# Preparation reordered around the first weights, block-diagonal operand built on the Vector engine, cross-term additions batched, smaller memsets and a later group-copy point

A Trainium2 kernel in raw Bass, reviewed for correctness before it was run.

## The reference

~~~python
import numpy as np
import jax
import jax.numpy as jnp
def _softmax(x, axis=-1):
    return jax.nn.softmax(x, axis=axis)
def _gelu(x):
    return jax.nn.gelu(x, approximate=True)
def _silu(x):
    return jax.nn.silu(x)
def _sigmoid(x):
    return jax.nn.sigmoid(x)
def _layernorm(x, axis=-1, eps=1e-05):
    m = jnp.mean(x, axis=axis, keepdims=True)
    v = jnp.var(x, axis=axis, keepdims=True)
    return (x - m) / jnp.sqrt(v + eps)
def _scatter_add(tgt, idx, src, axis=0):
    return tgt.at[idx].add(src)
def _segment_sum(src, seg, n):
    return jax.ops.segment_sum(src, seg, n)
kernel_name = 'mk_dlrm_tower_d1_rec_r8_67a9bd'
def setup_inputs(seed: int=0):
    np.random.seed(seed)
    _w = jnp.asarray
    def _rec_inputs():
        import jax
        import jax.numpy as jnp
        _tk = jax.random.key(seed)
        dense_ctx = jax.random.normal(jax.random.fold_in(_tk, 190), (512, 16), jnp.float32)
        ids = jnp.stack([jax.random.randint(jax.random.fold_in(_tk, 200 + f), (512,), 0, v, jnp.int32) for f, v in enumerate([1250, 1000, 12500, 12500, 125000, 1000, 125000, 12500, 125000, 1000, 1250, 12500, 12500, 1000, 1000, 125000, 125000, 1250, 125000, 1000, 12500, 1250, 12500, 12500, 1250, 1000])], axis=1)
        tbl_0 = 0.05 * jax.random.normal(jax.random.fold_in(_tk, 500 + 0), (1250, 32), jnp.float32)
        tbl_1 = 0.05 * jax.random.normal(jax.random.fold_in(_tk, 500 + 1), (1000, 32), jnp.float32)
        tbl_2 = 0.05 * jax.random.normal(jax.random.fold_in(_tk, 500 + 2), (12500, 32), jnp.float32)
        tbl_3 = 0.05 * jax.random.normal(jax.random.fold_in(_tk, 500 + 3), (12500, 32), jnp.float32)
        tbl_4 = 0.05 * jax.random.normal(jax.random.fold_in(_tk, 500 + 4), (125000, 32), jnp.float32)
        tbl_5 = 0.05 * jax.random.normal(jax.random.fold_in(_tk, 500 + 5), (1000, 32), jnp.float32)
        tbl_6 = 0.05 * jax.random.normal(jax.random.fold_in(_tk, 500 + 6), (125000, 32), jnp.float32)
        tbl_7 = 0.05 * jax.random.normal(jax.random.fold_in(_tk, 500 + 7), (12500, 32), jnp.float32)
        tbl_8 = 0.05 * jax.random.normal(jax.random.fold_in(_tk, 500 + 8), (125000, 32), jnp.float32)
        tbl_9 = 0.05 * jax.random.normal(jax.random.fold_in(_tk, 500 + 9), (1000, 32), jnp.float32)
        tbl_10 = 0.05 * jax.random.normal(jax.random.fold_in(_tk, 500 + 10), (1250, 32), jnp.float32)
        tbl_11 = 0.05 * jax.random.normal(jax.random.fold_in(_tk, 500 + 11), (12500, 32), jnp.float32)
        tbl_12 = 0.05 * jax.random.normal(jax.random.fold_in(_tk, 500 + 12), (12500, 32), jnp.float32)
        tbl_13 = 0.05 * jax.random.normal(jax.random.fold_in(_tk, 500 + 13), (1000, 32), jnp.float32)
        tbl_14 = 0.05 * jax.random.normal(jax.random.fold_in(_tk, 500 + 14), (1000, 32), jnp.float32)
        tbl_15 = 0.05 * jax.random.normal(jax.random.fold_in(_tk, 500 + 15), (125000, 32), jnp.float32)
        tbl_16 = 0.05 * jax.random.normal(jax.random.fold_in(_tk, 500 + 16), (125000, 32), jnp.float32)
        tbl_17 = 0.05 * jax.random.normal(jax.random.fold_in(_tk, 500 + 17), (1250, 32), jnp.float32)
        tbl_18 = 0.05 * jax.random.normal(jax.random.fold_in(_tk, 500 + 18), (125000, 32), jnp.float32)
        tbl_19 = 0.05 * jax.random.normal(jax.random.fold_in(_tk, 500 + 19), (1000, 32), jnp.float32)
        tbl_20 = 0.05 * jax.random.normal(jax.random.fold_in(_tk, 500 + 20), (12500, 32), jnp.float32)
        tbl_21 = 0.05 * jax.random.normal(jax.random.fold_in(_tk, 500 + 21), (1250, 32), jnp.float32)
        tbl_22 = 0.05 * jax.random.normal(jax.random.fold_in(_tk, 500 + 22), (12500, 32), jnp.float32)
        tbl_23 = 0.05 * jax.random.normal(jax.random.fold_in(_tk, 500 + 23), (12500, 32), jnp.float32)
        tbl_24 = 0.05 * jax.random.normal(jax.random.fold_in(_tk, 500 + 24), (1250, 32), jnp.float32)
        tbl_25 = 0.05 * jax.random.normal(jax.random.fold_in(_tk, 500 + 25), (1000, 32), jnp.float32)
        _rk = jax.random.fold_in(_tk, 7)
        W_top1 = 0.0606339 * jax.random.normal(jax.random.fold_in(_tk, 801), (272, 512), jnp.float32)
        W_top2 = 0.0441942 * jax.random.normal(jax.random.fold_in(_tk, 802), (512, 256), jnp.float32)
        W_top3 = 0.0625 * jax.random.normal(jax.random.fold_in(_tk, 803), (256, 1), jnp.float32)
        b_top1 = jnp.zeros((512,), jnp.float32)
        b_top2 = jnp.zeros((256,), jnp.float32)
        return (dense_ctx, ids, tbl_0, tbl_1, tbl_2, tbl_3, tbl_4, tbl_5, tbl_6, tbl_7, tbl_8, tbl_9, tbl_10, tbl_11, tbl_12, tbl_13, tbl_14, tbl_15, tbl_16, tbl_17, tbl_18, tbl_19, tbl_20, tbl_21, tbl_22, tbl_23, tbl_24, tbl_25, W_top1, b_top1, W_top2, b_top2, W_top3)
    dense_ctx, ids, tbl_0, tbl_1, tbl_2, tbl_3, tbl_4, tbl_5, tbl_6, tbl_7, tbl_8, tbl_9, tbl_10, tbl_11, tbl_12, tbl_13, tbl_14, tbl_15, tbl_16, tbl_17, tbl_18, tbl_19, tbl_20, tbl_21, tbl_22, tbl_23, tbl_24, tbl_25, W_top1, b_top1, W_top2, b_top2, W_top3 = _rec_inputs()
    def _L0_rec_setup():
        import jax, jax.numpy as jnp
        import numpy as np
        M_FIELDS = 26
        H1 = 128
        H2 = 128
        BATCH = 256
        EMB_K = 32
        def _cin_layer(x_prev, x0, W, b):
            return jnp.einsum('bik,bjk,hij->bhk', x_prev, x0, W) + b[None, :, None]
        key = jax.random.key(seed)
        k0, k1, k2, k3, k4 = jax.random.split(key, 5)
        inputs = jax.random.normal(k0, (BATCH, M_FIELDS, EMB_K), dtype=jnp.float32)
        W1 = jax.random.normal(k1, (H1, M_FIELDS, M_FIELDS), dtype=jnp.float32) * 0.05
        b1 = jax.random.normal(k2, (H1,), dtype=jnp.float32) * 0.05
        W2 = jax.random.normal(k3, (H2, H1, M_FIELDS), dtype=jnp.float32) * 0.05
        b2 = jax.random.normal(k4, (H2,), dtype=jnp.float32) * 0.05
        return {'inputs': inputs, 'W1': W1, 'b1': b1, 'W2': W2, 'b2': b2}
    _L0_rec_all = _L0_rec_setup()
    _L0_rec_in = {k: v for k, v in _L0_rec_all.items() if k in ('W1', 'b1', 'W2', 'b2')}
    del _L0_rec_all
    return {'dense_ctx': dense_ctx, 'ids': ids, 'tbl_0': tbl_0, 'tbl_1': tbl_1, 'tbl_2': tbl_2, 'tbl_3': tbl_3, 'tbl_4': tbl_4, 'tbl_5': tbl_5, 'tbl_6': tbl_6, 'tbl_7': tbl_7, 'tbl_8': tbl_8, 'tbl_9': tbl_9, 'tbl_10': tbl_10, 'tbl_11': tbl_11, 'tbl_12': tbl_12, 'tbl_13': tbl_13, 'tbl_14': tbl_14, 'tbl_15': tbl_15, 'tbl_16': tbl_16, 'tbl_17': tbl_17, 'tbl_18': tbl_18, 'tbl_19': tbl_19, 'tbl_20': tbl_20, 'tbl_21': tbl_21, 'tbl_22': tbl_22, 'tbl_23': tbl_23, 'tbl_24': tbl_24, 'tbl_25': tbl_25, 'W_top1': W_top1, 'b_top1': b_top1, 'W_top2': W_top2, 'b_top2': b_top2, 'W_top3': W_top3, 'L0_rec_W1': _L0_rec_in['W1'], 'L0_rec_b1': _L0_rec_in['b1'], 'L0_rec_W2': _L0_rec_in['W2'], 'L0_rec_b2': _L0_rec_in['b2']}
def reference(dense_ctx, ids, tbl_0, tbl_1, tbl_2, tbl_3, tbl_4, tbl_5, tbl_6, tbl_7, tbl_8, tbl_9, tbl_10, tbl_11, tbl_12, tbl_13, tbl_14, tbl_15, tbl_16, tbl_17, tbl_18, tbl_19, tbl_20, tbl_21, tbl_22, tbl_23, tbl_24, tbl_25, W_top1, b_top1, W_top2, b_top2, W_top3, L0_rec_W1, L0_rec_b1, L0_rec_W2, L0_rec_b2):
    import jax
    import jax.numpy as jnp
    def _L0_rec_ref(inputs, W1, b1, W2, b2):
        import jax, jax.numpy as jnp
        import numpy as np
        M_FIELDS = 26
        H1 = 128
        H2 = 128
        BATCH = 256
        EMB_K = 32
        def _cin_layer(x_prev, x0, W, b):
            return jnp.einsum('bik,bjk,hij->bhk', x_prev, x0, W) + b[None, :, None]
        x1 = _cin_layer(inputs, inputs, W1, b1)
        x2 = _cin_layer(x1, inputs, W2, b2)
        res = jnp.concatenate([x1, x2], axis=1)
        return jnp.sum(res, axis=-1)
    e = jnp.stack([tbl_0[ids[:, 0]], tbl_1[ids[:, 1]], tbl_2[ids[:, 2]], tbl_3[ids[:, 3]], tbl_4[ids[:, 4]], tbl_5[ids[:, 5]], tbl_6[ids[:, 6]], tbl_7[ids[:, 7]], tbl_8[ids[:, 8]], tbl_9[ids[:, 9]], tbl_10[ids[:, 10]], tbl_11[ids[:, 11]], tbl_12[ids[:, 12]], tbl_13[ids[:, 13]], tbl_14[ids[:, 14]], tbl_15[ids[:, 15]], tbl_16[ids[:, 16]], tbl_17[ids[:, 17]], tbl_18[ids[:, 18]], tbl_19[ids[:, 19]], tbl_20[ids[:, 20]], tbl_21[ids[:, 21]], tbl_22[ids[:, 22]], tbl_23[ids[:, 23]], tbl_24[ids[:, 24]], tbl_25[ids[:, 25]]], axis=1)
    z = _L0_rec_ref(e, L0_rec_W1, L0_rec_b1, L0_rec_W2, L0_rec_b2)
    z = z.reshape(z.shape[0], -1)
    h = jnp.concatenate([z, dense_ctx], axis=1)
    h = jnp.maximum(h @ W_top1 + b_top1, 0.0)
    h = jnp.maximum(h @ W_top2 + b_top2, 0.0)
    y = h @ W_top3
    return y
_drawn_inputs = setup_inputs
def setup_inputs(seed=0):
    import zlib
    import numpy as np
    out = dict(_drawn_inputs(seed))
    spreads = {'b_top1': (0.0, 2.0), 'b_top2': (0.0, 0.8)}
    factors = {'tbl_0': 8.0,
     'tbl_1': 8.0,
     'tbl_2': 8.0,
     'tbl_3': 8.0,
     'tbl_4': 8.0,
     'tbl_5': 8.0,
     'tbl_6': 8.0,
     'tbl_7': 8.0,
     'tbl_8': 8.0,
     'tbl_9': 8.0,
     'tbl_10': 8.0,
     'tbl_11': 8.0,
     'tbl_12': 8.0,
     'tbl_13': 8.0,
     'tbl_14': 8.0,
     'tbl_15': 8.0,
     'tbl_16': 8.0,
     'tbl_17': 8.0,
     'tbl_18': 8.0,
     'tbl_19': 8.0,
     'tbl_20': 8.0,
     'tbl_21': 7.843,
     'tbl_22': 8.0,
     'tbl_23': 8.0,
     'tbl_24': 8.0,
     'tbl_25': 8.0,
     'L0_rec_W1': 7.989,
     'L0_rec_W2': 4.2,
     'dense_ctx': 5.94}
    for name, (base, spread) in spreads.items():
        noise = np.random.default_rng([zlib.crc32(name.encode()), seed]).standard_normal(out[name].shape)
        drawn = base * np.exp(spread * noise) if base else spread * noise
        out[name] = jnp.asarray(drawn.astype(out[name].dtype))
    for name, factor in factors.items():
        out[name] = (out[name] * factor).astype(out[name].dtype)
    return out
~~~

## The kernel before

This version passed the check below.

~~~python
import concourse.bass as bass
from concourse import mybir
from contextlib import ExitStack
def dlrm_cin_tower(nc, x, out):
    fp32 = mybir.dt.float32
    i32 = mybir.dt.int32
    ALU = mybir.AluOpType
    ACT = mybir.ActivationFunctionType
    P = 128
    B, F = x["ids"].shape
    K = x["tbl_0"].shape[1]
    H = x["L0_rec_W1"].shape[0]
    DC = x["dense_ctx"].shape[1]
    O1 = x["W_top2"].shape[0]
    O2 = x["W_top3"].shape[0]
    T = B // P
    Q = P // K
    NG = P // Q
    HF = F // 2
    OFF = HF * (HF - 1) // 2
    NP = HF + OFF
    ONE = OFF
    EF = NP + 1
    MA = EF + F
    PB = MA
    NS = MA + NP
    DB = NP + 1
    DX = DB + NP
    ND = DX + HF * HF
    GP = 4
    NB = NG // GP
    RING = 4
    JG = -(-F // 4)
    W_AT_ONCE = 4
    C1, C2 = O1 // P, O2 // P
    PARTS = [0, HF, F - 6, F - 2, F]
    NPART = len(PARTS) - 1
    MC = HF - HF // 2
    def off(n):
        return OFF - n * (n + 1) // 2
    def run(n, half):
        return off(n), OFF - off(n) + 1 - half + n + 1
    def moved_to(n, half):
        return (MA, NP)[half] if n == 0 else 0
    ROWS = (NP + 1, NP)
    TALL = (MA + run(0, 0)[1], NP + run(0, 1)[1])
    SQ = (ONE + 1, OFF)
    COLS = HF + MC
    ctx = ExitStack()
    with ctx:
        def sb(name, shape, dt=fp32):
            return ctx.enter_context(nc.sbuf_tensor(name, shape, dt))
        def sem(name):
            return ctx.enter_context(nc.semaphore(name))
        idx = sb("idx", [P, T, F], i32)
        E = sb("E", [P, T, F, K])
        late = sb("late", [P, NS * NG + 2 * JG * P + 2 * (2 + C1 + C2) * P])
        taken = [0]
        def part(n):
            taken[0] += n * P
            return late[:, taken[0] - n * P:taken[0]].rearrange("p (n b) -> p n b", b=P)
        D = late[:, 0:F * ND].rearrange("p (j n) -> p j n", n=ND)
        PT1 = late[:, 0:NS * NG].rearrange("p (s g) -> p s g", g=NG)
        taken[0] = NS * NG
        PT = [sb("PT0", [P, NS, NG]), PT1]
        BD = [sb(f"BD{i}", [P, NG, Q * F]) for i in range(2)]
        CA = [sb(f"CA{i}", [P, F, P]) for i in range(2)]
        CB = [sb(f"CB{i}", [P, F, P]) for i in range(2)]
        G4 = [part(JG) for i in range(2)]
        w1 = sb("w1", [H, F, F])
        w2 = CA[1][:, :, :].rearrange("p a b -> p (a b)").rearrange("p (m j) -> p m j", j=F)
        w2T = CB[1]
        VP = []
        for rows in TALL:
            at = sum(v.shape[1] * v.shape[2] for v in VP)
            VP.append(CA[1][:, :, :].rearrange("p a b -> p (a b)")[:, at:at + HF * rows].rearrange(
                "p (j n) -> p j n", n=rows))
        PS = CB[1][:, :, :].rearrange("p a b -> p (a b)")[:, 0:HF ** 3].rearrange("p (j y x) -> p j y x", y=HF, x=HF)
        S = sb("S", [H, ND])
        V = [sb("VA", [TALL[0], COLS, H]), sb("VB", [TALL[1], COLS, H])]
        W1G = sb("W1G", [4 * F, JG, H])
        ident = sb("ident", [P, P])
        wt1 = sb("wt1", [P, 2, O1])
        wt1d = sb("wt1d", [DC, O1])
        wt2 = sb("wt2", [P, C1, O2])
        wt3 = sb("wt3", [P, C2])
        bt1 = sb("bt1", [P, C1])
        bt2 = sb("bt2", [P, C2])
        b12 = sb("b12", [P, 2])
        b12k = sb("b12k", [P, 2])
        dn = sb("dn", [P, T, DC])
        dT = sb("dT", [DC, T, P])
        z = [part(2) for i in range(2)]
        h1 = [part(C1) for i in range(2)]
        h2 = [part(C2) for i in range(2)]
        y = sb("y", [1, T, P])
        bank = [ctx.enter_context(nc.psum_tensor(f"bank{i}", [P, 512], fp32)) for i in range(8)]
        ids_in, w1_in, w2_in, b12_in, b1_in = sem("ids_in"), sem("w1_in"), sem("w2_in"), sem("b12_in"), sem("b1_in")
        top_in, dn_in = sem("top_in"), sem("dn_in")
        gathered = [[sem(f"gathered{t}_{p}") for p in range(len(PARTS) - 1)] for t in range(T)]
        ident_zero, ident_ok = sem("ident_zero"), sem("ident_ok")
        b12k_ok = sem("b12k_ok")
        s_ready = sem("s_ready")
        bd_zero = sem("bd_zero")
        prep_ps = sem("prep_ps")
        prep_sb = sem("prep_sb")
        cross_ok = sem("cross_ok")
        inner_ok = sem("inner_ok")
        chain = sem("chain")
        e_ok = sem("e_ok")
        bd_ok = sem("bd_ok")
        pair_ok = sem("pair_ok")
        c_ps = sem("c_ps")
        c_sb = sem("c_sb")
        g_in = [sem(f"g_in{i}") for i in range(2)]
        m_in = [[sem(f"m_in{h}_{i}") for i in range(2)] for h in range(2)]
        f_done = sem("f_done")
        z_ok = sem("z_ok")
        l1_ps, l1_ok = sem("l1_ps"), sem("l1_ok")
        l2_ps, l2_ok = sem("l2_ps"), sem("l2_ok")
        l3_ps, y_ok, y_out = sem("l3_ps"), sem("y_ok"), sem("y_out")
        prep = ([("w2T", j) for j in range(0, F, W_AT_ONCE)] + [("d", 0)] + [("D", j) for j in range(F)]
                + [("w1", s) for s in range(0, JG, W_AT_ONCE)])
        late_cross = [(h, c) for h in range(2) for c in range(0, HF, W_AT_ONCE)]
        late_inner = [(h, c) for h in range(2) for c in list(range(HF, COLS - 1, W_AT_ONCE)) + [COLS - 1]]
        N_CROSS = len(prep) + len(late_cross)
        N_ALL = N_CROSS + len(late_inner)
        N_W2T = -(-F // W_AT_ONCE)
        UNITS = 2 * NB
        MOVES = HF // 2
        def prep_bank(n):
            return bank[4 + n % RING] if n < N_CROSS else bank[6 + n % 2]
        def prep_free(n):
            return n - (RING if n < N_CROSS else 2) + 1
        def late_cols(c):
            return min(W_AT_ONCE, (HF if c < HF else COLS - 1 if c < COLS - 1 else COLS) - c)
        def late_rows(h, c):
            return TALL[h] if c == COLS - 1 else ROWS[h]
        def g_rows(s):
            return min(4, F - 4 * s)
        block = ctx.enter_context(nc.Block())
        @block.sync
        def _(sp):
            sp.dma_start(idx[:, :, :], x["ids"].rearrange("(t p) f -> p t f", p=P)).then_inc(ids_in, 16)
            sp.dma_start(w2[:, :, :], x["L0_rec_W2"][:, :, :]).then_inc(w2_in, 16)
            sp.dma_start(w1[:, :, :], x["L0_rec_W1"][:, :, :]).then_inc(w1_in, 16)
            b1c = x["L0_rec_b1"].rearrange("(h o) -> h o", o=1)
            b2c = x["L0_rec_b2"].rearrange("(h o) -> h o", o=1)
            sp.dma_start(S[:, ONE:ONE + 1], b1c).then_inc(b1_in, 16)
            sp.dma_start(b12[:, 0:1], b1c).then_inc(b12_in, 16)
            sp.dma_start(b12[:, 1:2], b2c).then_inc(b12_in, 16)
            sp.dma_start(dn[:, :, :], x["dense_ctx"].rearrange("(t p) c -> p t c", p=P)).then_inc(dn_in, 16)
            sp.dma_start(wt1[:, :, :], x["W_top1"][0:2 * P, :].rearrange("(c p) o -> p c o", p=P)).then_inc(top_in, 16)
            sp.dma_start(wt1d[:, :], x["W_top1"][2 * P:, :]).then_inc(top_in, 16)
            sp.dma_start(wt2[:, :, :], x["W_top2"].rearrange("(p c) o -> p c o", c=C1)).then_inc(top_in, 16)
            sp.dma_start(wt3[:, :], x["W_top3"].rearrange("(p c) o -> p (c o)", c=C2)).then_inc(top_in, 16)
            sp.dma_start(bt1[:, :], x["b_top1"].rearrange("(p c) -> p c", c=C1)).then_inc(top_in, 16)
            sp.dma_start(bt2[:, :], x["b_top2"].rearrange("(p c) -> p c", c=C2)).then_inc(top_in, 16)
            for t in range(T):
                C = (CA[t % 2], CB[t % 2])
                for half in range(2):
                    sp.wait_ge(c_sb, UNITS * t + NB * (half + 1))
                    for n in range(MOVES):
                        r0, k = run(n, half)
                        r1, c = moved_to(n, half), half * HF
                        sp.dma_start(C[half][r1:r1 + k, c + HF - 1 - n, :],
                                     C[half][r0:r0 + k, c + n, :]).then_inc(m_in[half][t % 2], 16)
                    if half:
                        continue
                    if t == 0:
                        sp.wait_ge(prep_ps, N_ALL)
                    if t >= 2:
                        sp.wait_ge(f_done, t - 1)
                    for q in range(4):
                        n = len(range(q, F, 4))
                        sp.dma_start(G4[t % 2][q * F:(q + 1) * F, 0:n, :],
                                     CA[t % 2][EF:EF + F, q::4, :]).then_inc(g_in[t % 2], 16)
            sp.wait_ge(y_ok, T)
            sp.dma_start(out.rearrange("b o -> o b"), y[:, :, :].rearrange("o t p -> o (t p)")).then_inc(y_out, 16)
            sp.wait_ge(y_out, 16)
        @block.gpsimd
        def _(pool):
            nc.gpsimd.memset(ident[:, :], 0.0).then_inc(ident_zero, 1)
            pool.wait_ge(ident_zero, 1)
            nc.gpsimd.affine_select(out=ident[:, :], in_=ident[:, :], compare_op=ALU.not_equal, fill=1.0, base=0,
                                    pattern=[[-1, P]], channel_multiplier=1).then_inc(ident_ok, 1)
            pool.wait_ge(ids_in, 16)
            for t in range(T):
                for p, (lo, hi) in enumerate(zip(PARTS, PARTS[1:])):
                    for f in range(lo, hi):
                        pool.indirect_dma_start(
                            out=E[:, t, f, :], out_offset=None, in_=x[f"tbl_{f}"][:, :],
                            in_offset=bass.IndirectOffsetOnAxis(ap=idx[:, t, f:f + 1], axis=0),
                        ).then_inc(gathered[t][p], 16)
        @block.vector
        def _(dve):
            links = [0]
            def link(ins):
                links[0] += 1
                ins.then_inc(chain, 1)
                dve.wait_ge(chain, links[0])
            for i in range(2):
                last = nc.vector.memset(BD[i][:, :, :], 0.0)
            last.then_inc(bd_zero, 1)
            dve.wait_ge(w1_in, 16)
            wf = w1[:, :, :].rearrange("p i j -> p (i j)")
            for half, base, sq in ((0, 0, SQ[0]), (HF, DB, DB + SQ[1])):
                d0 = half * (F + 1)
                nc.vector.tensor_copy(S[:, sq:sq + HF], wf[:, d0:d0 + (HF - 1) * (F + 1) + 1:F + 1])
                for n in range(1, HF):
                    nc.vector.tensor_tensor(S[:, base + off(n):base + off(n) + n], w1[:, half:half + n, half + n],
                                            w1[:, half + n, half:half + n], ALU.add)
            nc.vector.tensor_tensor(S[:, DX:].rearrange("p (a b) -> p a b", b=HF), w1[:, 0:HF, HF:],
                                    w1[:, HF:, 0:HF].rearrange("p b a -> p a b"), ALU.add).then_inc(s_ready, 1)
            dve.wait_ge(b12_in, 32)
            nc.vector.tensor_scalar(b12k[:, :], b12[:, :], float(K), None, ALU.mult).then_inc(b12k_ok, 1)
            def pairs(t):
                buf = PT[t % 2]
                if t == 1:
                    dve.wait_ge(prep_ps, N_ALL)
                if t >= 2:
                    dve.wait_ge(c_ps, UNITS * (t - 1))
                if t < 2:
                    nc.vector.memset(buf[:, ONE, :], 1.0)
                for p, (lo, hi) in enumerate(zip(PARTS, PARTS[1:])):
                    dve.wait_ge(gathered[t][p], 16 * (hi - lo))
                    nc.vector.transpose(buf[:, EF + lo:EF + hi, :].rearrange("p f g -> p (f g)"),
                                        E[:, t, lo:hi, :].rearrange("p f k -> p (f k)")).then_inc(e_ok, 1)
                    dve.wait_ge(e_ok, t * NPART + p + 1)
                    first, base = (EF, 0) if hi <= HF else (EF + HF, PB)
                    a, b = (lo, hi) if hi <= HF else (lo - HF, hi - HF)
                    e = buf[:, first:first + HF, :]
                    sq = base + SQ[base > 0]
                    last = nc.vector.tensor_tensor(buf[:, sq + a:sq + b, :], e[:, a:b, :], e[:, a:b, :], ALU.mult)
                    for n in range(max(a, 1), b):
                        last = nc.vector.tensor_tensor(buf[:, base + off(n):base + off(n) + n, :], e[:, 0:n, :],
                                                       e[:, n:n + 1, :].to_broadcast([P, n, NG]), ALU.mult)
                    last.then_inc(pair_ok, 1)
            Df = D[:, :, :].rearrange("p j n -> p (j n)")
            def add_cross():
                dve.wait_ge(prep_sb, len(prep))
                X = D[:, :, DX:].rearrange("p j (a b) -> p j a b", b=HF)
                sa, sb_ = SQ[0], DB + SQ[1]
                last = None
                for n in range(HF):
                    nc.vector.tensor_tensor(D[:, HF:, sa + n], D[:, HF:, sa + n], X[:, n, n, :], ALU.add)
                    nc.vector.tensor_tensor(D[:, 0:HF, sb_ + n], D[:, 0:HF, sb_ + n], X[:, HF + n, :, n], ALU.add)
                for order in range(2):
                    for n in range(1, HF):
                        a = D[:, HF:, off(n):off(n) + n]
                        b = D[:, 0:HF, DB + off(n):DB + off(n) + n]
                        xa, xb = ((X[:, 0:n, n, :].rearrange("p x b -> p b x"),
                                   X[:, HF:HF + n, :, n].rearrange("p x a -> p a x")),
                                  (X[:, n, 0:n, :].rearrange("p x b -> p b x"), X[:, HF + n, :, 0:n]))[order]
                        nc.vector.tensor_tensor(a, a, xa, ALU.add)
                        last = nc.vector.tensor_tensor(b, b, xb, ALU.add)
                    if order == 0:
                        link(last)
                last.then_inc(cross_ok, 1)
            def inner():
                for h, (j0, base) in enumerate(((0, 0), (HF, DB))):
                    link(nc.vector.memset(VP[h][:, :, :], 0.0))
                for h, (j0, base) in enumerate(((0, 0), (HF, DB))):
                    vp, sq = VP[h], SQ[h]
                    vf = vp.rearrange("p j n -> p (j n)")
                    for n in range(1, HF):
                        run_n = D[:, j0:j0 + n, base + off(n):base + off(n) + n]
                        last = nc.vector.tensor_tensor(PS[:, n, 0:n, 0:n], run_n, run_n.rearrange("p y x -> p x y"),
                                                       ALU.add)
                        nc.vector.tensor_tensor(vp[:, n, off(n):off(n) + n], D[:, j0 + n, base + off(n):base + off(n) + n],
                                                D[:, j0:j0 + n, base + sq + n], ALU.add)
                        first = j0 * ND + base + off(n)
                        nc.vector.tensor_tensor(vp[:, n, sq:sq + n], D[:, j0 + n, base + sq:base + sq + n],
                                                Df[:, first:first + (n - 1) * (ND + 1) + 1:ND + 1], ALU.add)
                    link(last)
                    for n in range(1, HF - 1):
                        nc.vector.tensor_tensor(vp[:, n + 1:, off(n):off(n) + n],
                                                D[:, j0 + n + 1:j0 + HF, base + off(n):base + off(n) + n],
                                                PS[:, n + 1:, n, 0:n], ALU.add)
                    first = j0 * ND + base + sq
                    last = nc.vector.tensor_copy(vf[:, sq::TALL[h] + 1][:, 0:HF],
                                                 Df[:, first:first + (HF - 1) * (ND + 1) + 1:ND + 1])
                    if h == 0:
                        last = nc.vector.tensor_copy(vp[:, :, ONE], D[:, 0:HF, ONE])
                    link(last)
                    for n in range(MOVES):
                        r0, k = run(n, h)
                        r1 = moved_to(n, h)
                        last = nc.vector.tensor_copy(vp[:, HF - 1 - n, r1:r1 + k], vp[:, n, r0:r0 + k])
                last.then_inc(inner_ok, 1)
            add_cross()
            pairs(0)
            inner()
            for t in range(1, T):
                pairs(t)
        @block.scalar
        def _(act):
            def empty(plan, first):
                for n, (kind, j) in enumerate(plan, first):
                    act.wait_ge(prep_ps, n + 1)
                    src = prep_bank(n)
                    if kind == "d":
                        dst, src = dT[:, :, :], src[0:DC, 0:T * P].rearrange("c (t p) -> c t p", p=P)
                    elif kind == "D":
                        dst, src = D[:, j, :], src[:, 0:ND]
                    else:
                        full = {"w2T": w2T, "w1": W1G}[kind]
                        m = min(W_AT_ONCE, full.shape[1] - j)
                        dst = full[:, j:j + m, :]
                        src = src[0:full.shape[0], 0:m * P].rearrange("p (j h) -> p j h", h=H)
                    nc.scalar.copy(dst, src).then_inc(prep_sb, 1)
            def empty_late(plan, first):
                for n, (h, c) in enumerate(plan, first):
                    act.wait_ge(prep_ps, n + 1)
                    m, rows = late_cols(c), late_rows(h, c)
                    nc.scalar.copy(V[h][0:rows, c:c + m, :], prep_bank(n)[0:rows, 0:m * P].rearrange(
                        "p (j h) -> p j h", h=H)).then_inc(prep_sb, 1)
            def block_diagonal(t):
                act.wait_ge(e_ok, NPART * (t + 1))
                if t == 0:
                    act.wait_ge(bd_zero, 1)
                if t >= 2:
                    act.wait_ge(c_ps, UNITS * (t - 1))
                for q in range(Q):
                    rows = slice(q * K, (q + 1) * K)
                    last = nc.scalar.copy(BD[t % 2][rows, :, q * F:(q + 1) * F],
                                          PT[t % 2][rows, EF:EF + F, :].rearrange("p f g -> p g f"))
                last.then_inc(bd_ok, 1)
            def moments(t):
                if t >= 2:
                    act.wait_ge(f_done, t - 1)
                for n in range(UNITS):
                    u = UNITS * t + n
                    act.wait_ge(c_ps, u + 1)
                    C, rows = ((CA, MA), (CB, NP))[n // NB]
                    g0 = (n % NB) * GP
                    dst = C[t % 2][0:rows, :, :].rearrange("s j (q g) -> s g q j", q=Q)[:, g0:g0 + GP, :, :]
                    src = bank[u % RING][0:rows, 0:GP * Q * F].rearrange("s (g q j) -> s g q j", g=GP, q=Q)
                    nc.scalar.copy(dst, src).then_inc(c_sb, 1)
            def z_out(t):
                act.wait_ge(f_done, t + 1)
                if t == 0:
                    act.wait_ge(b12k_ok, 1)
                if t >= 2:
                    act.wait_ge(l1_ps, t - 1)
                zb = bank[4 + t % 2]
                nc.scalar.activation(z[t % 2][:, 0, :], zb[:, P:2 * P], ACT.Identity, bias=b12k[:, 0:1])
                nc.scalar.activation(z[t % 2][:, 1, :], zb[:, 0:P], ACT.Identity, bias=b12k[:, 1:2]).then_inc(z_ok, 1)
            def relu(dst, src, bias, n):
                for c in range(n):
                    last = nc.scalar.activation(dst[:, c, :], src[:, c * P:(c + 1) * P], ACT.Relu,
                                                bias=bias[:, c:c + 1])
                return last
            def l1_out(t):
                act.wait_ge(l1_ps, t + 1)
                if t == 0:
                    act.wait_ge(top_in, 16 * 6)
                if t >= 2:
                    act.wait_ge(l2_ps, t - 1)
                relu(h1[t % 2], bank[6], bt1, C1).then_inc(l1_ok, 1)
            def l2_out(t):
                act.wait_ge(l2_ps, t + 1)
                if t >= 2:
                    act.wait_ge(l3_ps, t - 1)
                relu(h2[t % 2], bank[7], bt2, C2).then_inc(l2_ok, 1)
            def l3_out(t):
                act.wait_ge(l3_ps, t + 1)
                nc.scalar.copy(y[:, t, :], bank[7][0:1, 2 * P:3 * P]).then_inc(y_ok, 1)
            empty(prep, 0)
            block_diagonal(0)
            moments(0)
            empty_late(late_cross, len(prep))
            empty_late(late_inner, N_CROSS)
            for t in range(1, T):
                block_diagonal(t)
                z_out(t - 1)
                moments(t)
                l1_out(t - 1)
                l2_out(t - 1)
                l3_out(t - 1)
            z_out(T - 1)
            l1_out(T - 1)
            l2_out(T - 1)
            l3_out(T - 1)
        @block.tensor
        def _(pe):
            def fill(plan, first):
                for n, (kind, j) in enumerate(plan, first):
                    if n >= RING:
                        pe.wait_ge(prep_sb, n - RING + 1)
                    ps = prep_bank(n)
                    if kind == "w2T":
                        for i in range(j, min(j + W_AT_ONCE, F)):
                            last = nc.tensor.transpose(ps[:, (i - j) * P:(i - j + 1) * P], w2[:, :, i], ident[:, :])
                    elif kind == "d":
                        pe.wait_ge(dn_in, 16)
                        for t in range(T):
                            last = nc.tensor.transpose(ps[0:DC, t * P:(t + 1) * P], dn[:, t, :], ident[:, :])
                    elif kind == "D":
                        if j == 0:
                            pe.wait_ge(prep_sb, N_W2T)
                            pe.wait_ge(s_ready, 1)
                            pe.wait_ge(b1_in, 16)
                        last = nc.tensor.matmul(ps[:, 0:ND], w2T[:, j, :], S[:, :], start=True, stop=True)
                    elif kind == "w1":
                        for s in range(j, min(j + W_AT_ONCE, JG)):
                            k = g_rows(s) * F
                            src = w1[:, :, :].rearrange("h i j -> h (i j)")[:, 4 * s * F:4 * s * F + k]
                            last = nc.tensor.transpose(ps[0:k, (s - j) * P:(s - j + 1) * P], src, ident[:, :])
                    last.then_inc(prep_ps, 1)
            def fill_late(plan, first):
                for n, (h, c) in enumerate(plan, first):
                    pe.wait_ge(prep_sb, prep_free(n))
                    rows = late_rows(h, c)
                    for i in range(late_cols(c)):
                        if c < HF:
                            src = D[:, (1 - h) * HF + c + i, h * DB:h * DB + rows]
                        else:
                            src = VP[h][:, c + i - HF + HF - MC, 0:rows]
                        last = nc.tensor.transpose(prep_bank(n)[0:rows, i * P:(i + 1) * P], src, ident[:, :])
                    last.then_inc(prep_ps, 1)
            def moments(t):
                pe.wait_ge(pair_ok, NPART * t + 1)
                pe.wait_ge(bd_ok, t + 1)
                for n in range(UNITS):
                    u = UNITS * t + n
                    if n == NB:
                        pe.wait_ge(pair_ok, NPART * (t + 1))
                    if u >= RING:
                        pe.wait_ge(c_sb, u - RING + 1)
                    lo, m = ((0, MA), (PB, NP))[n // NB]
                    for i in range(GP):
                        g = (n % NB) * GP + i
                        last = nc.tensor.matmul(bank[u % RING][0:m, i * Q * F:(i + 1) * Q * F],
                                                PT[t % 2][:, lo:lo + m, g], BD[t % 2][:, g, :], start=True, stop=True)
                    last.then_inc(c_ps, 1)
            def final_cross(t, h):
                pe.wait_ge(c_sb, UNITS * t + NB * (h + 1))
                if h == 0 and t == 0:
                    pe.wait_ge(prep_sb, N_CROSS)
                if h == 0 and t >= 2:
                    pe.wait_ge(z_ok, t - 1)
                for j in range(HF):
                    nc.tensor.matmul(bank[4 + t % 2][:, 0:P], V[h][0:ROWS[h], j, :],
                                     (CA, CB)[h][t % 2][0:ROWS[h], (1 - h) * HF + j, :],
                                     start=(h == 0 and j == 0), stop=False)
            def final_inner(t, h):
                pe.wait_ge(m_in[h][t % 2], 16 * MOVES * (t // 2 + 1))
                if h == 0 and t == 0:
                    pe.wait_ge(prep_sb, N_ALL)
                for j in range(MC):
                    rows = TALL[h] if j == MC - 1 else ROWS[h]
                    nc.tensor.matmul(bank[4 + t % 2][:, 0:P], V[h][0:rows, HF + j, :],
                                     (CA, CB)[h][t % 2][0:rows, h * HF + HF - MC + j, :],
                                     start=False, stop=(h == 1 and j == MC - 1))
            def final_g(t):
                pe.wait_ge(g_in[t % 2], 64 * (t // 2 + 1))
                for s in range(JG):
                    k = g_rows(s) * F
                    last = nc.tensor.matmul(bank[4 + t % 2][:, P:2 * P], W1G[0:k, s, :], G4[t % 2][0:k, s, :],
                                            start=(s == 0), stop=(s == JG - 1))
                last.then_inc(f_done, 1)
            def layer1(t):
                pe.wait_ge(z_ok, t + 1)
                if t == 0:
                    pe.wait_ge(top_in, 16 * 6)
                if t >= 1:
                    pe.wait_ge(l1_ok, t)
                for c in range(C1):
                    dst = bank[6][:, c * P:(c + 1) * P]
                    for i in range(2):
                        nc.tensor.matmul(dst, wt1[:, i, c::C1], z[t % 2][:, i, :], start=(i == 0), stop=False)
                    last = nc.tensor.matmul(dst, wt1d[:, c::C1], dT[:, t, :], start=False, stop=True)
                last.then_inc(l1_ps, 1)
            def layer2(t):
                pe.wait_ge(l1_ok, t + 1)
                if t >= 1:
                    pe.wait_ge(l2_ok, t)
                for c in range(C2):
                    for i in range(C1):
                        last = nc.tensor.matmul(bank[7][:, c * P:(c + 1) * P], wt2[:, i, c::C2], h1[t % 2][:, i, :],
                                                start=(i == 0), stop=(i == C1 - 1))
                last.then_inc(l2_ps, 1)
            def layer3(t):
                pe.wait_ge(l2_ok, t + 1)
                if t >= 1:
                    pe.wait_ge(y_ok, t)
                for i in range(C2):
                    last = nc.tensor.matmul(bank[7][0:1, 2 * P:3 * P], wt3[:, i:i + 1], h2[t % 2][:, i, :],
                                            start=(i == 0), stop=(i == C2 - 1))
                last.then_inc(l3_ps, 1)
            pe.wait_ge(ident_ok, 1)
            pe.wait_ge(w2_in, 16)
            pe.wait_ge(w1_in, 16)
            fill(prep, 0)
            moments(0)
            pe.wait_ge(cross_ok, 1)
            fill_late(late_cross, len(prep))
            final_cross(0, 0)
            final_cross(0, 1)
            pe.wait_ge(inner_ok, 1)
            fill_late(late_inner, N_CROSS)
            final_inner(0, 0)
            final_inner(0, 1)
            final_g(0)
            for t in range(1, T):
                moments(t)
                layer1(t - 1)
                final_cross(t, 0)
                final_cross(t, 1)
                layer2(t - 1)
                final_inner(t, 0)
                final_inner(t, 1)
                layer3(t - 1)
                final_g(t)
            layer1(T - 1)
            layer2(T - 1)
            layer3(T - 1)
def kernel(**inputs):
    import numpy as _np
    import concourse.bacc as _bacc
    from concourse import mybir as _mybir
    from concourse.bass_utils import run_bass_kernel_spmd as _run
    nc = _bacc.Bacc("TRN2", target_bir_lowering=False, num_devices=1)
    arrays, args = {}, {}
    for name in inputs:
        a = _np.ascontiguousarray(inputs[name])
        arrays[f"in_{name}_dram"] = a
        args[name] = nc.dram_tensor(f"in_{name}_dram", a.shape, _mybir.dt.from_np(a.dtype), kind="ExternalInput").ap()
    rows = inputs["ids"].shape[0]
    out = nc.dram_tensor("out_0_dram", (rows, 1), _mybir.dt.float32, kind="ExternalOutput").ap()
    dlrm_cin_tower(nc, args, out)
    r = _run(nc, [arrays], core_ids=[0])
    return r.results[0]["out_0_dram"]
~~~

## The change

The change shortens the start of the tower. W1 is loaded and transposed first, so TensorE has work while W2 is still arriving, and the Vector engine forms the first batch tile's pairs before it folds the cross terms. The block-diagonal embedding operand is now copied by the Vector engine, part by part as gathers land, which frees ScalarE for PSUM evacuation. The 26 small square-term additions become two strided ones, only the VP columns that are transposed whole are zeroed, and the G4 copies are issued after both halves' moves.

~~~diff
--- before.py
+++ after.py
@@ -100,9 +100,8 @@
         gathered = [[sem(f"gathered{t}_{p}") for p in range(len(PARTS) - 1)] for t in range(T)]
         ident_zero, ident_ok = sem("ident_zero"), sem("ident_ok")
         b12k_ok = sem("b12k_ok")
         s_ready = sem("s_ready")
-        bd_zero = sem("bd_zero")
         prep_ps = sem("prep_ps")
         prep_sb = sem("prep_sb")
         cross_ok = sem("cross_ok")
         inner_ok = sem("inner_ok")
@@ -118,21 +117,23 @@
         z_ok = sem("z_ok")
         l1_ps, l1_ok = sem("l1_ps"), sem("l1_ok")
         l2_ps, l2_ok = sem("l2_ps"), sem("l2_ok")
         l3_ps, y_ok, y_out = sem("l3_ps"), sem("y_ok"), sem("y_out")
-        prep = ([("w2T", j) for j in range(0, F, W_AT_ONCE)] + [("d", 0)] + [("D", j) for j in range(F)]
-                + [("w1", s) for s in range(0, JG, W_AT_ONCE)])
+        W1_SLOTS = list(range(0, JG - 1, W_AT_ONCE)) + [JG - 1]
+        prep = ([("w1", s) for s in W1_SLOTS] + [("d", 0)] + [("w2T", j) for j in range(0, F, W_AT_ONCE)] + [("D", j) for j in range(F)])
         late_cross = [(h, c) for h in range(2) for c in range(0, HF, W_AT_ONCE)]
         late_inner = [(h, c) for h in range(2) for c in list(range(HF, COLS - 1, W_AT_ONCE)) + [COLS - 1]]
         N_CROSS = len(prep) + len(late_cross)
         N_ALL = N_CROSS + len(late_inner)
-        N_W2T = -(-F // W_AT_ONCE)
+        N_W2T = len(prep) - F
         UNITS = 2 * NB
         MOVES = HF // 2
         def prep_bank(n):
             return bank[4 + n % RING] if n < N_CROSS else bank[6 + n % 2]
         def prep_free(n):
             return n - (RING if n < N_CROSS else 2) + 1
+        def w1_slots(s):
+            return 1 if s == JG - 1 else min(W_AT_ONCE, JG - 1 - s)
         def late_cols(c):
             return min(W_AT_ONCE, (HF if c < HF else COLS - 1 if c < COLS - 1 else COLS) - c)
         def late_rows(h, c):
             return TALL[h] if c == COLS - 1 else ROWS[h]
@@ -141,10 +142,10 @@
         block = ctx.enter_context(nc.Block())
         @block.sync
         def _(sp):
             sp.dma_start(idx[:, :, :], x["ids"].rearrange("(t p) f -> p t f", p=P)).then_inc(ids_in, 16)
+            sp.dma_start(w1[:, :, :], x["L0_rec_W1"][:, :, :]).then_inc(w1_in, 16)
             sp.dma_start(w2[:, :, :], x["L0_rec_W2"][:, :, :]).then_inc(w2_in, 16)
-            sp.dma_start(w1[:, :, :], x["L0_rec_W1"][:, :, :]).then_inc(w1_in, 16)
             b1c = x["L0_rec_b1"].rearrange("(h o) -> h o", o=1)
             b2c = x["L0_rec_b2"].rearrange("(h o) -> h o", o=1)
             sp.dma_start(S[:, ONE:ONE + 1], b1c).then_inc(b1_in, 16)
             sp.dma_start(b12[:, 0:1], b1c).then_inc(b12_in, 16)
@@ -164,18 +165,16 @@
                         r0, k = run(n, half)
                         r1, c = moved_to(n, half), half * HF
                         sp.dma_start(C[half][r1:r1 + k, c + HF - 1 - n, :],
                                      C[half][r0:r0 + k, c + n, :]).then_inc(m_in[half][t % 2], 16)
-                    if half:
-                        continue
-                    if t == 0:
-                        sp.wait_ge(prep_ps, N_ALL)
-                    if t >= 2:
-                        sp.wait_ge(f_done, t - 1)
-                    for q in range(4):
-                        n = len(range(q, F, 4))
-                        sp.dma_start(G4[t % 2][q * F:(q + 1) * F, 0:n, :],
-                                     CA[t % 2][EF:EF + F, q::4, :]).then_inc(g_in[t % 2], 16)
+                if t == 0:
+                    sp.wait_ge(prep_ps, N_ALL)
+                if t >= 2:
+                    sp.wait_ge(f_done, t - 1)
+                for q in range(4):
+                    n = len(range(q, F, 4))
+                    sp.dma_start(G4[t % 2][q * F:(q + 1) * F, 0:n, :],
+                                 CA[t % 2][EF:EF + F, q::4, :]).then_inc(g_in[t % 2], 16)
             sp.wait_ge(y_ok, T)
             sp.dma_start(out.rearrange("b o -> o b"), y[:, :, :].rearrange("o t p -> o (t p)")).then_inc(y_out, 16)
             sp.wait_ge(y_out, 16)
         @block.gpsimd
@@ -199,10 +198,9 @@
                 links[0] += 1
                 ins.then_inc(chain, 1)
                 dve.wait_ge(chain, links[0])
             for i in range(2):
-                last = nc.vector.memset(BD[i][:, :, :], 0.0)
-            last.then_inc(bd_zero, 1)
+                nc.vector.memset(BD[i][:, :, :], 0.0)
             dve.wait_ge(w1_in, 16)
             wf = w1[:, :, :].rearrange("p i j -> p (i j)")
             for half, base, sq in ((0, 0, SQ[0]), (HF, DB, DB + SQ[1])):
                 d0 = half * (F + 1)
@@ -226,8 +224,14 @@
                     dve.wait_ge(gathered[t][p], 16 * (hi - lo))
                     nc.vector.transpose(buf[:, EF + lo:EF + hi, :].rearrange("p f g -> p (f g)"),
                                         E[:, t, lo:hi, :].rearrange("p f k -> p (f k)")).then_inc(e_ok, 1)
                     dve.wait_ge(e_ok, t * NPART + p + 1)
+                    for q in range(Q):
+                        rows = slice(q * K, (q + 1) * K)
+                        last = nc.vector.tensor_copy(BD[t % 2][rows, :, q * F + lo:q * F + hi],
+                                                     buf[rows, EF + lo:EF + hi, :].rearrange("p f g -> p g f"))
+                    if hi == F:
+                        last.then_inc(bd_ok, 1)
                     first, base = (EF, 0) if hi <= HF else (EF + HF, PB)
                     a, b = (lo, hi) if hi <= HF else (lo - HF, hi - HF)
                     e = buf[:, first:first + HF, :]
                     sq = base + SQ[base > 0]
@@ -241,11 +245,14 @@
                 dve.wait_ge(prep_sb, len(prep))
                 X = D[:, :, DX:].rearrange("p j (a b) -> p j a b", b=HF)
                 sa, sb_ = SQ[0], DB + SQ[1]
                 last = None
-                for n in range(HF):
-                    nc.vector.tensor_tensor(D[:, HF:, sa + n], D[:, HF:, sa + n], X[:, n, n, :], ALU.add)
-                    nc.vector.tensor_tensor(D[:, 0:HF, sb_ + n], D[:, 0:HF, sb_ + n], X[:, HF + n, :, n], ALU.add)
+                a, b = D[:, HF:, sa:sa + HF], D[:, 0:HF, sb_:sb_ + HF]
+                xa = Df[:, DX:DX + HF * (ND + HF)].rearrange("p (n w) -> p n w", w=ND + HF)[:, :, 0:HF]
+                at = HF * ND + DX
+                xb = late[:, at:at + HF * (ND + 1)].rearrange("p (n w) -> p n w", w=ND + 1)[:, :, 0:HF * HF:HF]
+                nc.vector.tensor_tensor(a, a, xa.rearrange("p n b -> p b n"), ALU.add)
+                nc.vector.tensor_tensor(b, b, xb.rearrange("p n a -> p a n"), ALU.add)
                 for order in range(2):
                     for n in range(1, HF):
                         a = D[:, HF:, off(n):off(n) + n]
                         b = D[:, 0:HF, DB + off(n):DB + off(n) + n]
@@ -258,9 +265,9 @@
                         link(last)
                 last.then_inc(cross_ok, 1)
             def inner():
                 for h, (j0, base) in enumerate(((0, 0), (HF, DB))):
-                    link(nc.vector.memset(VP[h][:, :, :], 0.0))
+                    link(nc.vector.memset(VP[h][:, HF - MC:, :], 0.0))
                 for h, (j0, base) in enumerate(((0, 0), (HF, DB))):
                     vp, sq = VP[h], SQ[h]
                     vf = vp.rearrange("p j n -> p (j n)")
                     for n in range(1, HF):
@@ -287,10 +294,10 @@
                         r0, k = run(n, h)
                         r1 = moved_to(n, h)
                         last = nc.vector.tensor_copy(vp[:, HF - 1 - n, r1:r1 + k], vp[:, n, r0:r0 + k])
                 last.then_inc(inner_ok, 1)
+            pairs(0)
             add_cross()
-            pairs(0)
             inner()
             for t in range(1, T):
                 pairs(t)
         @block.scalar
@@ -302,31 +309,21 @@
                     if kind == "d":
                         dst, src = dT[:, :, :], src[0:DC, 0:T * P].rearrange("c (t p) -> c t p", p=P)
                     elif kind == "D":
                         dst, src = D[:, j, :], src[:, 0:ND]
+                    elif kind == "w1":
+                        m, rows = w1_slots(j), g_rows(j) * F
+                        dst, src = W1G[0:rows, j:j + m, :], src[0:rows, 0:m * P].rearrange("p (j h) -> p j h", h=H)
                     else:
-                        full = {"w2T": w2T, "w1": W1G}[kind]
-                        m = min(W_AT_ONCE, full.shape[1] - j)
-                        dst = full[:, j:j + m, :]
-                        src = src[0:full.shape[0], 0:m * P].rearrange("p (j h) -> p j h", h=H)
+                        m = min(W_AT_ONCE, F - j)
+                        dst, src = w2T[:, j:j + m, :], src[:, 0:m * P].rearrange("p (j h) -> p j h", h=H)
                     nc.scalar.copy(dst, src).then_inc(prep_sb, 1)
             def empty_late(plan, first):
                 for n, (h, c) in enumerate(plan, first):
                     act.wait_ge(prep_ps, n + 1)
                     m, rows = late_cols(c), late_rows(h, c)
                     nc.scalar.copy(V[h][0:rows, c:c + m, :], prep_bank(n)[0:rows, 0:m * P].rearrange(
                         "p (j h) -> p j h", h=H)).then_inc(prep_sb, 1)
-            def block_diagonal(t):
-                act.wait_ge(e_ok, NPART * (t + 1))
-                if t == 0:
-                    act.wait_ge(bd_zero, 1)
-                if t >= 2:
-                    act.wait_ge(c_ps, UNITS * (t - 1))
-                for q in range(Q):
-                    rows = slice(q * K, (q + 1) * K)
-                    last = nc.scalar.copy(BD[t % 2][rows, :, q * F:(q + 1) * F],
-                                          PT[t % 2][rows, EF:EF + F, :].rearrange("p f g -> p g f"))
-                last.then_inc(bd_ok, 1)
             def moments(t):
                 if t >= 2:
                     act.wait_ge(f_done, t - 1)
                 for n in range(UNITS):
@@ -366,14 +363,12 @@
             def l3_out(t):
                 act.wait_ge(l3_ps, t + 1)
                 nc.scalar.copy(y[:, t, :], bank[7][0:1, 2 * P:3 * P]).then_inc(y_ok, 1)
             empty(prep, 0)
-            block_diagonal(0)
             moments(0)
             empty_late(late_cross, len(prep))
             empty_late(late_inner, N_CROSS)
             for t in range(1, T):
-                block_diagonal(t)
                 z_out(t - 1)
                 moments(t)
                 l1_out(t - 1)
                 l2_out(t - 1)
@@ -389,8 +384,9 @@
                     if n >= RING:
                         pe.wait_ge(prep_sb, n - RING + 1)
                     ps = prep_bank(n)
                     if kind == "w2T":
+                        pe.wait_ge(w2_in, 16)
                         for i in range(j, min(j + W_AT_ONCE, F)):
                             last = nc.tensor.transpose(ps[:, (i - j) * P:(i - j + 1) * P], w2[:, :, i], ident[:, :])
                     elif kind == "d":
                         pe.wait_ge(dn_in, 16)
@@ -402,9 +398,9 @@
                             pe.wait_ge(s_ready, 1)
                             pe.wait_ge(b1_in, 16)
                         last = nc.tensor.matmul(ps[:, 0:ND], w2T[:, j, :], S[:, :], start=True, stop=True)
                     elif kind == "w1":
-                        for s in range(j, min(j + W_AT_ONCE, JG)):
+                        for s in range(j, j + w1_slots(j)):
                             k = g_rows(s) * F
                             src = w1[:, :, :].rearrange("h i j -> h (i j)")[:, 4 * s * F:4 * s * F + k]
                             last = nc.tensor.transpose(ps[0:k, (s - j) * P:(s - j + 1) * P], src, ident[:, :])
                     last.then_inc(prep_ps, 1)
@@ -489,9 +485,8 @@
                     last = nc.tensor.matmul(bank[7][0:1, 2 * P:3 * P], wt3[:, i:i + 1], h2[t % 2][:, i, :],
                                             start=(i == 0), stop=(i == C2 - 1))
                 last.then_inc(l3_ps, 1)
             pe.wait_ge(ident_ok, 1)
-            pe.wait_ge(w2_in, 16)
             pe.wait_ge(w1_in, 16)
             fill(prep, 0)
             moments(0)
             pe.wait_ge(cross_ok, 1)
~~~

## The check

The check is the build for the chip, then a run in the instruction-level simulator with its race detector on. The run must end, and the outputs must be finite and agree with the reference within bounds. The ways it can end:

A. it passes
B. a data race: two accesses to the same memory (SBUF, PSUM or DRAM) that nothing orders, a PSUM bank conflict among them
C. a semaphore race: a wait that different increments can meet, or an increment or clear that is not ordered with a wait and can change what the wait sees
D. deadlock or hang: instructions wait on each other for ever, whether the build finds the cycle, the simulator stops, or the run times out
E. NaN or inf turns up in an output or on the way
F. wrong values: finite, but they differ from the reference by more than the check allows
G. a read of memory that was never written or still holds another tile's data, or an access out of bounds
H. the build refuses the kernel: no space, an operand or instruction that the hardware rules do not allow, or a check of the builder such as low-precision accumulation
I. the chip stops the program with an error

## The review, before the run

Constants: F=26, HF=13, OFF=78, NP=91, EF=92, MA=118, DB=92, DX=183, ND=352, JG=7, T=4, UNITS=16, MC=7, TALL=(120, 92).

**BD, now written by VectorE.** This place deserves the least trust, because `bd_zero` and ScalarE's `c_ps` wait are gone.
- Zeroing before the copies: both memsets precede the transpose that increments `e_ok`, and `dve.wait_ge(e_ok, t * NPART + p + 1)` precedes the copies. The same wait covers their read of `buf`.
- Reuse: `pairs(t)` for t>=2 waits `c_ps >= UNITS * (t - 1)`, so `moments(t-2)` has finished with BD and PT.
- Consumer: `bd_ok` rises once per t, on the last copy of the part with `hi == F`. PE waits `bd_ok >= t + 1`, which also covers all E rows. Part 0 products come from `pair_ok >= 4t + 1`.
- Shapes are [32, 32, hi-lo] on both sides, at partitions 0/32/64/96. Each copy has one input, so no instruction pairs two quadrants.

**Prep order and ring.**
- The list is w1 at 0..2, d at 3, w2T at 4..10 and D at 11..36, so len=37. `N_W2T = len(prep) - F` = 11, so the first D matmul waits for every w2T copy.
- N_CROSS=45 and N_ALL=51.
- The first late-inner fill, n=45, uses bank 7, last used by n=43, and waits `prep_sb >= 44`. n=46 uses bank 6 (last 42) and waits 45.
- n=44 uses bank 4, and `final_cross(0, 0)` waits 45 before writing it.

**Uninitialised PSUM.**
- W1 slots now go first into fresh banks. The groups are 0..3, 4..5 and 6, with 104, 104 and 52 rows. ScalarE copies exactly `g_rows(j) * F` rows, so the unwritten rows of slot 6 are never read.
- `final_g` reads only 52 rows of W1G slot 6.

**add_cross.**
- `xa` at (n, b) has offset 183 + 365n + b, which is X[n, n, b].
- `xb` at (n, a) has offset 4759 + 353n + 13a, which is X[13+n, a, n]. Its largest offset is 9151, the last word of D. The slice reaches 9348, inside `late`'s 10528.
- Destinations are the square columns (79..91, 170..182), disjoint from X. `cross_ok`, on the last addition, precedes their use in TensorE's `late_cross` fills.

**VP partial memset.**
- Late transposes read columns 6..12 only, and those are zeroed.
- Columns 0..5 are read only by the moves, rows off(n) to sq+n. Pair blocks m<=n, the ONE row (h=0), squares and the diagonal are each written there before the second link.
- The overlay on w2/w2T is safe behind `prep_sb >= 37`.

**Calling pairs(0) first.** It touches PT0, BD[0] and E, none inside `late`. It waits only on gathers and itself. PE reaches `moments(0)` after `s_ready`, which is issued earlier on VectorE, so no cycle forms. `pairs(1)` overlays D and still waits `prep_ps >= N_ALL`.

**SP order.**
- G4 copies come after both halves' moves. At t=0 the half-1 moves need `c_sb >= 16`; then `prep_ps >= 51` needs only the late fills. PE needs G4 only in `final_g`.
- For t>=2 the half-1 moves are ordered by `c_sb`, since ScalarE's `moments(t)` waited `f_done >= t - 1`. That also orders `m_in[1]` increments after the earlier PE wait.
- `m_in` gets 96 and `g_in` 64 per use, matching the waits.
- G4 reads CA rows 92..117. Moves write rows up to 21 or 118..119, so they do not overlap.

**Loads.** `w2_in` is waited at each w2T fill and `w1_in` before any fill. S still waits `w1_in` and D waits `b1_in`.

**Numerics.** Every sum keeps the same fp32 terms.

No suspicion remains open. What is left is a builder rule on the new strided access patterns or a finer same-engine ordering rule in the race detector.

Chances: A 0.90, B 0.04, C 0.01, D 0.01, E 0.005, F 0.015, G 0.01, H 0.01, I 0.00.

Forecast: A

## The result

The version passed the check.

## An earlier try

An earlier version of this change read memory that it had not written, or went out of bounds:

~~~text
RuntimeError: Attempt to read data for psum tensor bank5 (id: 6) accessed memory that's partially uninitialized
~~~

From that version to this one:

~~~diff
--- before.py
+++ after.py
@@ -101,7 +101,6 @@
         ident_zero, ident_ok = sem("ident_zero"), sem("ident_ok")
         b12k_ok = sem("b12k_ok")
         s_ready = sem("s_ready")
-        bd_zero = sem("bd_zero")
         prep_ps = sem("prep_ps")
         prep_sb = sem("prep_sb")
         cross_ok = sem("cross_ok")
@@ -119,7 +118,8 @@
         l1_ps, l1_ok = sem("l1_ps"), sem("l1_ok")
         l2_ps, l2_ok = sem("l2_ps"), sem("l2_ok")
         l3_ps, y_ok, y_out = sem("l3_ps"), sem("y_ok"), sem("y_out")
-        prep = ([("w1", s) for s in range(0, JG, W_AT_ONCE)] + [("d", 0)] + [("w2T", j) for j in range(0, F, W_AT_ONCE)] + [("D", j) for j in range(F)])
+        W1_SLOTS = list(range(0, JG - 1, W_AT_ONCE)) + [JG - 1]
+        prep = ([("w1", s) for s in W1_SLOTS] + [("d", 0)] + [("w2T", j) for j in range(0, F, W_AT_ONCE)] + [("D", j) for j in range(F)])
         late_cross = [(h, c) for h in range(2) for c in range(0, HF, W_AT_ONCE)]
         late_inner = [(h, c) for h in range(2) for c in list(range(HF, COLS - 1, W_AT_ONCE)) + [COLS - 1]]
         N_CROSS = len(prep) + len(late_cross)
@@ -131,6 +131,8 @@
             return bank[4 + n % RING] if n < N_CROSS else bank[6 + n % 2]
         def prep_free(n):
             return n - (RING if n < N_CROSS else 2) + 1
+        def w1_slots(s):
+            return 1 if s == JG - 1 else min(W_AT_ONCE, JG - 1 - s)
         def late_cols(c):
             return min(W_AT_ONCE, (HF if c < HF else COLS - 1 if c < COLS - 1 else COLS) - c)
         def late_rows(h, c):
@@ -164,16 +166,14 @@
                         r1, c = moved_to(n, half), half * HF
                         sp.dma_start(C[half][r1:r1 + k, c + HF - 1 - n, :],
                                      C[half][r0:r0 + k, c + n, :]).then_inc(m_in[half][t % 2], 16)
-                    if half:
-                        continue
-                    if t == 0:
-                        sp.wait_ge(prep_ps, N_ALL)
-                    if t >= 2:
-                        sp.wait_ge(f_done, t - 1)
-                    for q in range(4):
-                        n = len(range(q, F, 4))
-                        sp.dma_start(G4[t % 2][q * F:(q + 1) * F, 0:n, :],
-                                     CA[t % 2][EF:EF + F, q::4, :]).then_inc(g_in[t % 2], 16)
+                if t == 0:
+                    sp.wait_ge(prep_ps, N_ALL)
+                if t >= 2:
+                    sp.wait_ge(f_done, t - 1)
+                for q in range(4):
+                    n = len(range(q, F, 4))
+                    sp.dma_start(G4[t % 2][q * F:(q + 1) * F, 0:n, :],
+                                 CA[t % 2][EF:EF + F, q::4, :]).then_inc(g_in[t % 2], 16)
             sp.wait_ge(y_ok, T)
             sp.dma_start(out.rearrange("b o -> o b"), y[:, :, :].rearrange("o t p -> o (t p)")).then_inc(y_out, 16)
             sp.wait_ge(y_out, 16)
@@ -199,8 +199,7 @@
                 ins.then_inc(chain, 1)
                 dve.wait_ge(chain, links[0])
             for i in range(2):
-                last = nc.vector.memset(BD[i][:, :, :], 0.0)
-            last.then_inc(bd_zero, 1)
+                nc.vector.memset(BD[i][:, :, :], 0.0)
             dve.wait_ge(w1_in, 16)
             wf = w1[:, :, :].rearrange("p i j -> p (i j)")
             for half, base, sq in ((0, 0, SQ[0]), (HF, DB, DB + SQ[1])):
@@ -226,6 +225,12 @@
                     nc.vector.transpose(buf[:, EF + lo:EF + hi, :].rearrange("p f g -> p (f g)"),
                                         E[:, t, lo:hi, :].rearrange("p f k -> p (f k)")).then_inc(e_ok, 1)
                     dve.wait_ge(e_ok, t * NPART + p + 1)
+                    for q in range(Q):
+                        rows = slice(q * K, (q + 1) * K)
+                        last = nc.vector.tensor_copy(BD[t % 2][rows, :, q * F + lo:q * F + hi],
+                                                     buf[rows, EF + lo:EF + hi, :].rearrange("p f g -> p g f"))
+                    if hi == F:
+                        last.then_inc(bd_ok, 1)
                     first, base = (EF, 0) if hi <= HF else (EF + HF, PB)
                     a, b = (lo, hi) if hi <= HF else (lo - HF, hi - HF)
                     e = buf[:, first:first + HF, :]
@@ -305,11 +310,12 @@
                         dst, src = dT[:, :, :], src[0:DC, 0:T * P].rearrange("c (t p) -> c t p", p=P)
                     elif kind == "D":
                         dst, src = D[:, j, :], src[:, 0:ND]
+                    elif kind == "w1":
+                        m, rows = w1_slots(j), g_rows(j) * F
+                        dst, src = W1G[0:rows, j:j + m, :], src[0:rows, 0:m * P].rearrange("p (j h) -> p j h", h=H)
                     else:
-                        full = {"w2T": w2T, "w1": W1G}[kind]
-                        m = min(W_AT_ONCE, full.shape[1] - j)
-                        dst = full[:, j:j + m, :]
-                        src = src[0:full.shape[0], 0:m * P].rearrange("p (j h) -> p j h", h=H)
+                        m = min(W_AT_ONCE, F - j)
+                        dst, src = w2T[:, j:j + m, :], src[:, 0:m * P].rearrange("p (j h) -> p j h", h=H)
                     nc.scalar.copy(dst, src).then_inc(prep_sb, 1)
             def empty_late(plan, first):
                 for n, (h, c) in enumerate(plan, first):
@@ -317,17 +323,6 @@
                     m, rows = late_cols(c), late_rows(h, c)
                     nc.scalar.copy(V[h][0:rows, c:c + m, :], prep_bank(n)[0:rows, 0:m * P].rearrange(
                         "p (j h) -> p j h", h=H)).then_inc(prep_sb, 1)
-            def block_diagonal(t):
-                act.wait_ge(e_ok, NPART * (t + 1))
-                if t == 0:
-                    act.wait_ge(bd_zero, 1)
-                if t >= 2:
-                    act.wait_ge(c_ps, UNITS * (t - 1))
-                for q in range(Q):
-                    rows = slice(q * K, (q + 1) * K)
-                    last = nc.scalar.copy(BD[t % 2][rows, :, q * F:(q + 1) * F],
-                                          PT[t % 2][rows, EF:EF + F, :].rearrange("p f g -> p g f"))
-                last.then_inc(bd_ok, 1)
             def moments(t):
                 if t >= 2:
                     act.wait_ge(f_done, t - 1)
@@ -369,12 +364,10 @@
                 act.wait_ge(l3_ps, t + 1)
                 nc.scalar.copy(y[:, t, :], bank[7][0:1, 2 * P:3 * P]).then_inc(y_ok, 1)
             empty(prep, 0)
-            block_diagonal(0)
             moments(0)
             empty_late(late_cross, len(prep))
             empty_late(late_inner, N_CROSS)
             for t in range(1, T):
-                block_diagonal(t)
                 z_out(t - 1)
                 moments(t)
                 l1_out(t - 1)
@@ -406,7 +399,7 @@
                             pe.wait_ge(b1_in, 16)
                         last = nc.tensor.matmul(ps[:, 0:ND], w2T[:, j, :], S[:, :], start=True, stop=True)
                     elif kind == "w1":
-                        for s in range(j, min(j + W_AT_ONCE, JG)):
+                        for s in range(j, j + w1_slots(j)):
                             k = g_rows(s) * F
                             src = w1[:, :, :].rearrange("h i j -> h (i j)")[:, 4 * s * F:4 * s * F + k]
                             last = nc.tensor.transpose(ps[0:k, (s - j) * P:(s - j + 1) * P], src, ident[:, :])
~~~

## Why

The earlier try decides the riskiest place, the W1 transposes through PSUM. It planned W1 as `[("w1", s) for s in range(0, JG, W_AT_ONCE)]`, so with JG=7 the groups were slots 0..3 and 4..6. The second group is n=1, and `prep_bank(1)` is bank 5, the bank named in the message.

Slot 6 has `g_rows(6)` = 2, so its transpose writes 52 rows. The old copy took `src[0:full.shape[0], 0:m * P]`, which is 104 rows by 384 columns. Rows 52..103 of columns 256..383 had never been written.

The version before the change had the same wide copy and passed. There W1 came last, at n=34 and n=35. The second group used bank 7, and the full-width w2T transposes at n=3 had already filled all 128 rows and 512 columns of it. The extra rows were old finite data that `final_g` never uses, since it reads `W1G[0:k, s, :]`. Moving W1 to the front removed that accidental cover.

The present version gives slot 6 its own group through `W1_SLOTS`, and copies `src[0:rows, 0:m * P]` with `rows = g_rows(j) * F`. Groups 0..3 and 4..5 are uniformly 104 rows and group 6 is 52, so each copy reads just what its transposes wrote.

The other places rest on the passing run and on the code:

- **BD.** The two memsets come before the transposes on VectorE, and `dve.wait_ge(e_ok, t * NPART + p + 1)` stands between them and the copies. For t>=2, `c_ps >= UNITS * (t - 1)` at the top of `pairs` shows that TensorE has finished with that buffer. The increment under `if hi == F:` gives one `bd_ok` per trip against `bd_ok >= t + 1`. An increment per part would have let TensorE start on a partly copied BD.
- **w2T before D.** `N_W2T = len(prep) - F` is 11, which counts the three W1 groups, the `d` entry and the seven w2T groups now ahead of D. The old count of 7 would have admitted the first D matmuls before the last w2T copies, though the ring wait `prep_sb >= n - RING + 1` (8 for the first D, one more for each next) by itself orders each D matmul after the copy of the one w2T column it reads.
- **Batched cross terms.** `xa` steps ND + HF = 365 words, which is X[n, n, b]. `xb` steps ND + 1 = 353 with an inner step of HF, which is X[HF + n, a, n]. Its last word is 9151, the end of D. The slice runs to 9348, past D, so it is taken from `late`.
- **Smaller VP memset.** Whole-column transposes read columns 6..12, the zeroed ones. Columns 0..5 are read only by the moves, over rows that the pair blocks, the ONE row (h=0) and the squares have filled.
- **G4 after both halves.** At t>=2 the half-1 moves no longer follow the SP wait on `f_done`. Their `c_sb` wait still implies it, because ScalarE's `moments(t)` waits `f_done >= t - 1` before it writes CA and CB.
- **pairs(0) first.** It waits only on gathers and on its own `e_ok`, and touches nothing in `late`.

The earlier try lacked the VectorE BD copies and the SP move, and its error does not show how its other parts would have fared. Only the final pass vouches for them, all together. Neither a `bd_ok` increment per part nor an unchanged `N_W2T` was run.

## On a chip

By the Trainium skill's "PSUM — Partial Sum Buffer", PSUM on a chip reads 0.0 in the first kernel of a process and afterwards keeps whatever earlier kernels left, so the earlier try's read would probably have returned zeros or old data without an error there. By its "SBUF — State Buffer", a VectorE copy in a 2-port mode locks GpSimd out of descriptor writing, so the new fp32 BD copies may delay the GpSimd gathers; this concerns time, not results, and no chip run is shown.

## The review in hindsight

The forecast of a pass was right. The step that decided it is in the paragraph on uninitialised PSUM: "W1 slots now go first into fresh banks", with groups of 104, 104 and 52 rows, and "ScalarE copies exactly `g_rows(j) * F` rows, so the unwritten rows of slot 6 are never read." That is the very place where the earlier try failed, and the row counts close it. The check that `final_g` reads 52 rows of slot 6 completes it on the SBUF side.

One flaw is of ranking. The review named BD as the place deserving the least trust, but the move of a partly written group to a fresh bank carried at least as much risk. It also did not say that the old order had hidden the wide copy behind banks already filled by w2T; the plan and `prep_bank` show that without a run. The remaining counts, such as `N_W2T` = 11, the late-fill banks and the offsets of `xa` and `xb`, hold when recounted.

## What to carry to other kernels

When work is moved to the front of a kernel, recheck every PSUM read against what that buffer's own writers produce there, because an over-wide read may have been covered only by earlier users of the bank. Where a group ends in a shorter member, split it off or size the copy per member, as `W1_SLOTS` and `g_rows` do here. After reordering a plan whose position feeds semaphore counts, recompute each constant derived from it.
